# A change to a kernel

A Trainium2 kernel in Tile. Each change is traced through the code before it is run; then its result is given, and at the end why.

## The inputs

The reference program's inputs, by name, type and shape:

~~~text
x: float32 [4, 512, 256]
ctx_1024: float32 [4, 512, 256]
g_xattn: float32 [2]
g_ffn: float32 [2]
L0_xattn_wq: float32 [256, 256]
L0_xattn_bq: float32 [256]
L0_xattn_wk: float32 [256, 256]
L0_xattn_bk: float32 [256]
L0_xattn_wv: float32 [256, 256]
L0_xattn_bv: float32 [256]
L0_xattn_wo: float32 [256, 256]
L0_xattn_bo: float32 [256]
L0_xattn_pos_bias: float32 [512, 512]
L0_xattn_gamma: float32 [256]
L0_xattn_beta: float32 [256]
L0_xattn_w1: float32 [256, 1024]
L0_xattn_b1: float32 [1024]
L0_xattn_w2: float32 [1024, 256]
L0_xattn_b2: float32 [256]
L0_ffn_w_router: float32 [8, 256]
L0_ffn_w1_stack: float32 [8, 256, 256]
L0_ffn_w2_stack: float32 [8, 256, 256]
L0_ffn_ws1: float32 [512, 256]
L0_ffn_ws2: float32 [256, 512]
L1_xattn_Wq: float32 [256, 256]
L1_xattn_Wk: float32 [256, 256]
L1_xattn_Wv: float32 [256, 256]
L1_xattn_gru_wih: float32 [768, 256]
L1_xattn_gru_whh: float32 [768, 256]
L1_xattn_gru_bih: float32 [768]
L1_xattn_gru_bhh: float32 [768]
L1_xattn_slot_norm_w: float32 [256]
L1_xattn_input_norm_w: float32 [256]
L1_ffn_router_w: float32 [8, 256]
L1_ffn_gate_w: float32 [8, 256, 512]
L1_ffn_gate_b: float32 [8, 512]
L1_ffn_up_w: float32 [8, 256, 512]
L1_ffn_up_b: float32 [8, 512]
L1_ffn_down_w: float32 [8, 512, 256]
L1_ffn_down_b: float32 [8, 256]
~~~

## The kernel

This version passes the check below. Parts that the changes do not touch are left out, as marked.

~~~python
from contextlib import ExitStack
import concourse.bass as bass
import concourse.tile as tile
from concourse import mybir
from concourse.masks import make_identity
from concourse._compat import with_exitstack
FP = mybir.dt.float32
AF = mybir.ActivationFunctionType
ALU = mybir.AluOpType
AX = mybir.AxisListType
P = 128
B, T, D = 4, 512, 256
NT = T // P
ND = D // P
H = 1024
NH = H // P
E = 8
FS = 512
FF = 512
NFF = FF // P
WIN = 64
ITERS = 3
N = B * T
BLK = 256
KB = BLK // P
CAP = N
# ... lines 27 to 33 stand in the diff
FAR = 4 * N
AWAY = 4 * ROWS
I32 = mybir.dt.int32
ROW_VECS = ["bv", "bo", "gamma", "beta", "b2"]
ROW_W = len(ROW_VECS) * D + 4
COL_VECS = {
    "bq": 2, "bk": 2, "b1": NH, "snw": 2, "inw": 2, "bih": 6, "bhh": 6,
    "gate_b": E * NFF, "up_b": E * NFF,
}
COL_AT = {}
_at = 0
for _k, _n in COL_VECS.items():
    COL_AT[_k] = _at
    _at += _n
COL_W = _at
@with_exitstack
def flamingo_kernel(
    ctx: ExitStack, tc: tile.TileContext,
    x, cx, rows, cols, wqkvo, pos_bias, w1, w2,
    router0, w1_stack, w2_stack, ws1, ws2,
    wqkv1, wih, whh,
    router1, gate_w, up_w, down_w, down_b, out,
):
    nc = tc.nc
    PSUM = bass.MemoryType.PSUM
    const = ctx.enter_context(tc.tile_pool(name="const", bufs=1))
    wst = ctx.enter_context(tc.tile_pool(name="wst", bufs=5))
    small = ctx.enter_context(tc.tile_pool(name="small", bufs=4))
    ps_mm = ctx.enter_context(tc.tile_pool(name="ps_mm", bufs=4, space=PSUM))
    ps_tr = ctx.enter_context(tc.tile_pool(name="ps_tr", bufs=2, space=PSUM))
    ps_tok = ctx.enter_context(tc.tile_pool(name="ps_tok", bufs=2, space=PSUM))
    def mm_tile():
        return ps_mm.tile([P, T], FP, tag="mm", name="mm")
    def tr_tile():
        return ps_tr.tile([P, T], FP, tag="tr", name="tr")
    def tok_tile():
        return ps_tok.tile([P, 2, D], FP, tag="tok", name="tok")
    def chunked(w):
        return w.rearrange("(n p) f -> p n f", p=P)
    def load_w(name, *parts):
        n = sum(w.shape[0] // P for w in parts)
        f = parts[0].shape[1]
        t = wst.tile([P, n, f], FP, tag="w", name=name)
        at = 0
        for w in parts:
            k = w.shape[0] // P
            nc.sync.dma_start(out=t[:, at : at + k, :], in_=chunked(w))
            at += k
        return t
    xs, cs = [], []
    for b in range(B):
        xt = const.tile([P, NT, D], FP, tag=f"x{b}", name=f"x{b}")
        ct = const.tile([P, NT, D], FP, tag=f"c{b}", name=f"c{b}")
        xs.append(xt)
        cs.append(ct)
    def load_tokens(b):
        nc.sync.dma_start(out=xs[b], in_=chunked(x[b]))
        nc.sync.dma_start(out=cs[b], in_=chunked(cx[b]))
    half = NT // 2
    for g in range(2):
        part = slice(g * half, (g + 1) * half)
        nc.sync.dma_start(out=xs[0][:, part, :], in_=chunked(x[0])[:, part, :])
    nc.sync.dma_start(out=cs[0], in_=chunked(cx[0]))
    wqkvo_t = wst.tile([P, 4 * ND, D], FP, tag="w", name="wqkvo_t")
    for g in range(2):
        part = slice(g * 2 * ND, (g + 1) * 2 * ND)
        nc.sync.dma_start(out=wqkvo_t[:, part, :], in_=chunked(wqkvo)[:, part, :])
    col_t = const.tile([P, COL_W], FP, tag="cols", name="col_t")
    nc.scalar.dma_start(out=col_t, in_=cols)
    gcol = const.tile([P, 2, ND], FP, tag="gcol", name="gcol")
    row_t = const.tile([P, ROW_W], FP, tag="rows", name="row_t")
    ident = const.tile([P, P], FP, tag="ident", name="ident")
    make_identity(nc, ident)
    ones = const.tile([P, P], FP, tag="ones", name="ones")
    nc.gpsimd.memset(ones, 1.0)
# ... lines 109 to 123 left out
    def row_b(name, n=NT):
        return row(name).unsqueeze(1).to_broadcast([P, n, D])
# ... lines 126 to 149 left out
    full = iota("full", [[0, E], [BLK, E]], [P, E, E])
    slot = iota("slot", [[1, NBLK], [0, E]], [P, NBLK, E])
# ... lines 152 to 157 left out
    dram = ctx.enter_context(tc.tile_pool(name="dram", bufs=1, space=bass.MemoryType.DRAM))
    zero = const.tile([P, W1], FP, tag="zero", name="zero")
    nc.gpsimd.memset(zero, 0.0)
    sorted_x = dram.tile([ROWS, D], FP, tag="sorted_x", name="sorted_x")
    sorted_x1 = dram.tile([ROWS, W1], FP, tag="sorted_x1", name="sorted_x1")
    sorted_y = dram.tile([NBLK * BLK, D], FP, tag="sorted_y", name="sorted_y")
# ... lines 164 to 171 left out
    def clear(rows, width):
        for at, n in [(h, 1024) for h in range(0, E * CAP, 1024)] + [(E * CAP, BLK)]:
            nc.sync.dma_start(
                out=rows[at : at + n, :].rearrange("(p k) d -> p k d", p=P),
                in_=zero[:, :width].unsqueeze(1).to_broadcast([P, n // P, width]),
# ... lines 177 to 220 left out
    class Experts:
        def __init__(self, name, rows, rw, norm_eps, gate):
            self.name, self.rw, self.norm_eps, self.gate = name, rw, norm_eps, gate
            self.xs, self.ys = rows, sorted_y
# ... lines 225 to 236 left out
        def choose(self, lp):
# ... lines 238 to 243 left out
            def bc(a):
                return a.unsqueeze(2).to_broadcast(shape)
            def pick(hot, src, mx, tag):
                cand = s8(tag + "c")
                nc.vector.tensor_tensor(cand, src, bc(mx), ALU.is_equal)
                nc.vector.tensor_tensor(
                    cand, cand, rev.unsqueeze(1).to_broadcast(shape), ALU.mult
# ... lines 251 to 267 left out
            both = small.tile([P, NT + 1, E], FP, tag="both", name="both", bufs=2)
# ... lines 269 to 290 left out
            self.w.append(w)
            self.hots.append(hots)
            self.picked.append(both)
        def count(self):
# ... lines 295 to 297 left out
            for i in range(1, NT + 1):
                nc.tensor.matmul(
                    pp[:, i * E :], ones, flat[:, : (NT + 1 - i) * E],
# ... lines 301 to 303 left out
        def locate(self, pp):
            b = len(self.row)
            rows_at = small.tile([P, NT + 1, E], FP, tag="rows_at", name="rows_at", bufs=2)
            nc.vector.tensor_tensor(
                rows_at, pp.rearrange("p (a b) -> p a b", b=E),
                self.base.unsqueeze(1).to_broadcast([P, NT + 1, E]), ALU.add,
# ... lines 310 to 320 left out
            at = small.tile([P, 2 * NT], I32, tag="at", name="at", bufs=2)
            nc.vector.tensor_copy(at, row)
            self.row.append(row)
            return at
        def scatter(self, xn, at, tiles, last=False):
            for i in tiles:
                for k in range(2):
# ... lines 328 to 333 left out
                    tc.declare_no_dep(
                        ins.ins, group=self.name, reason="rows of other tokens"
                    )
                    tc.add_to_no_dep_group(self.name, ins.ins)
                    if last:
                        tc.declare_no_dep(ins.ins, group="early", reason="rows of full blocks")
# ... lines 340 to 347 left out
        def compare(self, n, op, name):
            more = small.tile([P, E, E], FP, tag="s88", name="more")
            nc.vector.tensor_tensor(more, n.unsqueeze(2).to_broadcast([P, E, E]), full, op)
            return self.sum8(more, name)
        def begun(self):
            return self.compare(self.rows_taken(), ALU.is_gt, "count")
        def upto(self, count):
            before = small.tile([P, E, E], FP, tag="s88", name="before")
            nc.vector.tensor_tensor(
                before, count.unsqueeze(1).to_broadcast([P, E, E]), upto, ALU.mult
            )
            return self.sum8(before, "ends")
        def plan(self, name, slots, ends, step, first=None):
            past = small.tile([P, NBLK, E], FP, tag="past", name="past", bufs=1)
            past = past[:, :slots, :]
            nc.vector.tensor_tensor(
                past, slot[:, :slots, :], ends.unsqueeze(1).to_broadcast([P, slots, E]), ALU.is_ge
# ... lines 365 to 367 left out
            nc.vector.tensor_tensor(
                past, past, step.unsqueeze(1).to_broadcast([P, slots, E]), ALU.mult
            )
            start = small.tile([P, NBLK], FP, tag="start", name="start", bufs=1)
# ... lines 372 to 374 left out
            if first is not None:
                nc.vector.tensor_scalar(start, start, first, None, ALU.add)
            nc.vector.tensor_scalar(start, start, float(BLK), None, ALU.mult)
            nc.vector.scalar_tensor_tensor(start, who, float(CAP), start, ALU.mult, ALU.add)
            tab = const.tile([P, 3, slots], I32, tag=f"tab{name}", name=f"tab{name}")
            nc.vector.tensor_copy(tab[:, 2, :], who)
            nc.vector.tensor_scalar(tab[:, 0, :], who, float(E - 1), None, ALU.min)
            nc.vector.tensor_scalar(tab[:, 1, :], start, float(ROWS - BLK), None, ALU.min)
            return tab, who
        def blocks(self):
            count = self.begun()
            ends = self.upto(count)
            self.tab, _ = self.plan(self.name, NBLK, ends, count)
            self.shift = shift = const.tile([P, E], FP, tag="shift", name="shift")
            nc.vector.tensor_tensor(shift, ends, count, ALU.subtract)
            nc.vector.scalar_tensor_tensor(
                shift, shift, float(BLK), region, ALU.mult, ALU.subtract
            )
        def place(self, b):
            shape = [P, 2 * NT, E]
            by = small.tile(shape, FP, tag="by", name="by", bufs=2)
            nc.vector.tensor_tensor(
                by, self.hots[b].rearrange("p k a b -> p (k a) b"),
                self.shift.unsqueeze(1).to_broadcast(shape), ALU.mult,
            )
            off = small.tile([P, 2 * NT], FP, tag="off", name="off", bufs=2)
            nc.vector.tensor_reduce(off, by, AX.X, ALU.add)
            back = const.tile([P, 2 * NT], I32, tag=f"back{b}", name=f"back{b}")
            nc.vector.tensor_tensor(back, off, self.row[b], ALU.add)
            self.back.append(back)
        def early(self):
            n = self.rows_taken()
            nc.vector.tensor_scalar(n, n, float(BLK), None, ALU.subtract)
            fulls = self.compare(n, ALU.is_ge, "count")
            ends = self.upto(fulls)
            taken = const.tile([P, E], FP, tag="taken", name="taken")
            nc.vector.tensor_tensor(taken, fulls, ends, ALU.subtract)
            nc.vector.tensor_scalar(taken, taken, float(EARLY), 0.0, ALU.add, ALU.max)
            nc.vector.tensor_tensor(taken, taken, fulls, ALU.min)
            self.taken = taken
            self.done = const.tile([P, E], FP, tag="done", name="done")
            nc.vector.scalar_tensor_tensor(
                self.done, taken, float(BLK), region, ALU.mult, ALU.add
            )
            return self.plan("early", EARLY, self.upto(taken), taken)
        def late(self):
            count = self.begun()
            left = small.tile([P, E], FP, tag="left", name="left")
            nc.vector.tensor_tensor(left, count, self.taken, ALU.subtract)
            step = small.tile([P, E], FP, tag="step", name="step")
            nc.vector.tensor_copy(step, count)
            nc.vector.tensor_tensor(
                step[:, : E - 1], step[:, : E - 1], self.taken[:, 1:], ALU.subtract
            )
            return self.plan(
                "late", NBLK - EARLY, self.upto(left), step, first=self.taken[:, 0:1]
            )
        def label_rows(self, xr, b):
            row = self.row[b]
            nc.vector.tensor_copy(xr[:, :, AT_2 + 1], row[:, :NT])
            nc.vector.tensor_tensor(
                xr[:, :, AT_DIFF + 1], row[:, NT:], row[:, :NT], ALU.subtract
            )
        def label(self, xr, b):
            hots, w = self.hots[b], self.w[b]
            nc.vector.tensor_copy(xr[:, :, AT_2], w[:, 1, :])
            nc.vector.tensor_tensor(xr[:, :, AT_DIFF], w[:, 0, :], w[:, 1, :], ALU.subtract)
            nc.vector.tensor_scalar(xr[:, :, AT_TOKEN], token, float(b * T), None, ALU.add)
            which = small.tile([P, 2, NT, E], FP, tag="which", name="which", bufs=2)
            for k in range(2):
                nc.vector.tensor_tensor(
                    which[:, k], hots[:, k], number.unsqueeze(1).to_broadcast([P, NT, E]),
                    ALU.mult,
                )
            nc.vector.tensor_reduce(xr[:, :, AT_2 + 2], which[:, 0], AX.X, ALU.add)
            second = small.tile([P, NT], FP, tag="second", name="second", bufs=2)
            nc.vector.tensor_reduce(second, which[:, 1], AX.X, ALU.add)
            nc.vector.tensor_tensor(
                xr[:, :, AT_DIFF + 2], second, xr[:, :, AT_2 + 2], ALU.subtract
            )
        def block(self, s, tab=None):
            tab = self.tab if tab is None else tab
            sp = [mybir.EngineType.SP]
            why = "a sum of eight zeros and ones, bounded by min"
            e = nc.values_load(
                tab[0:1, 0, s : s + 1], engines=sp, min_val=0, max_val=E - 1,
                skip_runtime_bounds_check_because=why,
            )
            at = nc.values_load(
                tab[0:1, 1, s : s + 1], engines=sp, min_val=0, max_val=ROWS - BLK,
# ... lines 465 to 470 stand in the diff
            return nc.sync.dma_start(out=xb, in_=self.rows(self.xs, at))
        def turn(self, pool, xb, evac=evac):
            tp = tr_tile()
            for c in range(ND):
                for k in range(KB):
                    at_c = c * BLK + k * P
                    nc.tensor.transpose(
                        tp[:, at_c : at_c + P], xb[:, k, c * P : (c + 1) * P], ident
                    )
            xT = pool.tile([P, ND, BLK], FP, tag="xT", name="xT")
            evac(xT.rearrange("p c t -> p (c t)"), tp)
            return xT
        def store(self, pool, s, op, evac=evac):
            yb = pool.tile([P, KB, D], FP, tag="yb", name="yb")
            evac(yb, op)
            nc.sync.dma_start(out=self.rows(self.ys, s * BLK), in_=yb)
        def gather(self, got, b, tiles):
            for n, i in enumerate(tiles):
                for k in range(2):
                    q = k * NT + i
                    nc.gpsimd.indirect_dma_start(
                        out=got[:, 2 * n + k, :], out_offset=None, in_=self.ys[:, :],
                        in_offset=bass.IndirectOffsetOnAxis(
                            ap=self.back[b][:, q : q + 1], axis=0
                        ),
                    )
        def combine(self, got, b, i, n):
            acc = xs[b][:, i, :]
            for k in range(2):
                nc.vector.scalar_tensor_tensor(
                    acc, got[:, 2 * n + k, :], self.w[b][:, k, i : i + 1], acc,
                    ALU.mult, ALU.add,
                )
    moe0 = Experts("moe0", sorted_x, rw0, 0.0, tg[:, 2:3])
    moe1 = Experts("moe1", sorted_x1, rw1, 1e-9, tg[:, 3:4])
    in_order = {
        mybir.EngineType.PE, mybir.EngineType.DVE, mybir.EngineType.Activation,
        mybir.EngineType.SP,
    }
    bp1 = ctx.enter_context(tc.tile_pool(name="b1", bufs=1))
    bp2 = ctx.enter_context(tc.tile_pool(name="b2", bufs=2))
    st_a = ExitStack()
    ap = st_a.enter_context(tc.tile_pool(name="a1", bufs=1))
    ap2 = st_a.enter_context(tc.tile_pool(name="a2", bufs=2))
    st_o = ExitStack()
    st_o.enter_context(tc.manual_schedule(engines=in_order))
    pw = ap.tile([P, NT, T], FP, tag="h1T", name="pw", bufs=2)
    for i in range(NT):
        js = slice(max(i - 1, 0) * P, min(i + 2, NT) * P)
        nc.sync.dma_start(out=pw[:, i, js], in_=chunked(pos_bias)[:, i, js])
    nc.sync.dma_start(out=row_t, in_=rows.partition_broadcast(P))
    load_tokens(1)
    for k, v in enumerate(("gamma", "beta")):
        i = ROW_VECS.index(v) * D
        nc.sync.dma_start(out=gcol[:, k, :], in_=rows[i : i + D].rearrange("(c p) -> p c", p=P))
    w1_t = load_w("w1_t", w1)
    w2_t = load_w("w2_t", w2)
    load_tokens(2)
    ws = wst.tile([P, 2 * ND, FS], FP, tag="w", name="ws")
    ws_t = ws[:, :ND, :]
    ws2_t = ws[:, ND:, :].rearrange("p n (m d) -> p (n m) d", d=D)
    nc.sync.dma_start(out=ws_t, in_=chunked(ws1))
    nc.sync.dma_start(out=ws2_t, in_=chunked(ws2))
    nc.sync.dma_start(out=rw0, in_=chunked(router0))
    load_tokens(3)
    nc.sync.dma_start(out=wqkv1_t, in_=chunked(wqkv1))
    nc.sync.dma_start(out=rw1, in_=chunked(router1))
    clear(sorted_x, D)
    act, dve, pool = nc.scalar.copy, nc.vector.tensor_copy, nc.gpsimd
    A = [{} for _ in range(B)]
    TILES = range(NT)
    EDGE = 2 * P
    def wq(c, o):
        return feat(wqkvo_t, c, o)
    def wk(c, o):
        return feat(wqkvo_t, ND + c, o)
    def wv(c):
        return wqkvo_t[:, 2 * ND + c, :]
    def wo(c):
        return wqkvo_t[:, 3 * ND + c, :]
    class Norm:
        def __init__(self, tag):
            self.st = small.tile([P, NT, 6], FP, tag=f"st{tag}", name="st", bufs=2)
            self.mv = small.tile([P, NT, 2], FP, tag=f"mv{tag}", name="mv", bufs=2)
            self.ve = small.tile([P, NT], FP, tag=f"ve{tag}", name="ve", bufs=2)
            self.rs = small.tile([P, NT], FP, tag=f"rs{tag}", name="rs", bufs=2)
        def stats(self, src, tiles=TILES):
            for i in tiles:
                nc.vector.bn_stats(self.st[:, i, :], src[:, i, :])
                nc.vector.bn_aggr(self.mv[:, i, :], self.st[:, i, :])
        def power(self, part=slice(0, NT)):
            nc.vector.tensor_scalar(
                self.ve[:, part], self.mv[:, part, 1], 1.0, 1e-5, ALU.mult, ALU.add
            )
            pool.tensor_tensor(self.rs[:, part], self.ve[:, part], mhalf[:, part], ALU.pow)
        def apply(self, dst, src, tiles=TILES):
            for i in tiles:
                nc.vector.tensor_scalar(
                    dst[:, i, :], src[:, i, :], self.mv[:, i, 0:1], self.rs[:, i : i + 1],
                    ALU.subtract, ALU.mult,
                )
    ew = [ap.tile([P, 3, EDGE + 2], FP, tag=f"ew{h}", name=f"ew{h}") for h in range(2)]
    base = ap.tile([P, T], FP, tag="base", name="base")
    nm = small.tile([P, NT], FP, tag="nm", name="nm")
    far = small.tile([P, NT], FP, tag="far", name="far")
    def near(i):
        return slice(max(i - 1, 0) * P, min(i + 2, NT) * P)
    def window_max():
        for i in TILES:
            js = near(i)
            at = js.start - (i - 1) * P
            pool.tensor_tensor(
                pw[:, i, js], pw[:, i, js], inside[:, at : at + js.stop - js.start], ALU.mult
            )
            nc.vector.tensor_reduce(nm[:, i : i + 1], pw[:, i, js], AX.X, ALU.max, negate=True)
    def window_exp():
        for i in TILES:
            nc.scalar.activation(
                pw[:, i, near(i)], pw[:, i, near(i)], AF.Exp, bias=nm[:, i : i + 1]
            )
        nc.scalar.activation(far, nm, AF.Exp)
    def window_turn():
        def turned(*pairs):
            tp = tr_tile()
            for k, (i, j) in enumerate(pairs):
                nc.tensor.transpose(
                    tp[:, k * P : (k + 1) * P], pw[:, i, j * P : (j + 1) * P], ident
                )
            return tp
        def both(tp):
            return tp.rearrange("p (j t) -> p j t", j=2)
        act(ew[0][:, 0:2, :EDGE], both(turned((0, 0), (1, 0), (0, 1), (1, 1))))
        dve(ew[1][:, 1:3, :EDGE], both(turned((2, 2), (3, 2), (2, 3), (3, 3))))
        tp = turned((1, 2), (2, 1))
        act(ew[0][:, 2, P:EDGE], tp[:, :P])
        act(ew[1][:, 0, :P], tp[:, P : 2 * P])
        tp = tr_tile()
        for i in TILES:
            nc.tensor.transpose(
                tp[:, i * P : (i + 1) * P], far[:, i : i + 1].to_broadcast([P, P]), ident
            )
        dve(base, tp)
    mixed = [const.tile([P, D], FP, tag=f"mix{k}", name="mixed") for k in range(3)]
    def mix_rows():
        nc.scalar.activation(tg, row_t[:, ROW_W - 4 :], AF.Tanh)
        pool.tensor_tensor(mixed[2], row("beta"), row("b2"), ALU.add)
        for k, v in enumerate(("gamma", "beta")):
            pool.tensor_scalar(mixed[k], row(v), tg[:, 0:1], None, ALU.mult)
    def spread(v):
        return v.unsqueeze(1).to_broadcast([P, NT, D])
    def in_stats(b, tiles=TILES):
# ... lines 622 to 627 left out
    def in_apply(b, tiles=TILES, eng=pool):
# ... lines 629 to 718 left out
    def attend(b, behind=()):
# ... lines 720 to 740 left out
        for fn, of in behind:
            fn(*of)
# ... lines 743 to 774 left out
    def ff_in(b, **between):
        a = A[b]
        a["h1T"] = []
        for fc in range(NH):
            if fc % 4 == 0:
                a["h1T"].append(ap.tile([P, NH // 2, T], FP, tag="h1T", name="h1T", bufs=2))
# ... lines 781 to 783 left out
            for fn, of in between.get(f"f{fc}", ()):
                fn(*of)
# ... lines 786 to 803 left out
    def out_apply(b, tiles=TILES):
# ... lines 805 to 824 left out
    def moe_turn(b):
# ... lines 826 to 828 left out
        a["lp"] = moe0.logits(a["xnT"])
    def moe_choose(b):
        moe0.choose(A[b]["lp"])
    def moe_count(b):
        A[b]["pp"] = moe0.count()
    def moe_locate(b):
        a = A[b]
        moe0.scatter(a["xn"], moe0.locate(a["pp"]), TILES)
# ... lines 837 to 840 left out
    def shared_in(b, **between):
        a = A[b]
        hs = a["hs"] = bp1.tile([P, FS // P, T], FP, tag="hs", name="hs")
        for f in range(FS // P):
# ... lines 845 to 847 left out
            for fn, of in between.get(f"f{f}", ()):
                fn(*of)
# ... lines 850 to 963 left out
    def product_turn():
        both = []
        for at in (0, ND):
# ... lines 967 to 975 left out
            both.append(w)
# ... lines 977 to 987 left out
            tp = tr_tile()
            for i in TILES:
                nc.tensor.transpose(
                    tp[:, i * P : (i + 1) * P], cs[b][:, i, c * P : (c + 1) * P], ident
                )
            if c == 0:
                nc.vector.tensor_scalar(pT[:, c, :], tp, col("inw", c), None, ALU.mult)
            else:
                nc.scalar.activation(pT[:, c, :], tp, AF.Copy, scale=col("inw", c))
        return pT
    def ctx_keys(b, pT):
        kT = kpool.tile([P, ND, T], FP, tag=f"kT{b}", name=f"kT{b}")
        for o in range(ND):
            kp = mm_tile()
            project(kp, [(feat(wkq, c, o), pT[:, c, :]) for c in range(ND)])
            if o == 0:
                nc.vector.tensor_scalar(kT[:, o, :], kp, col("snw", o), None, ALU.mult)
            else:
                nc.scalar.activation(kT[:, o, :], kp, AF.Copy, scale=col("snw", o))
        kTs.append(kT)
    def ctx_values(b, pT):
        for g in range(NT // 2):
            vp = tok_tile()
            for k in range(2):
                project(
                    vp[:, k, :],
                    [
                        (tokens(pT, c, 2 * g + k), wqkv1_t[:, 2 * ND + c, :])
                        for c in range(ND)
                    ],
                )
            (act, dve)[g](cs[b][:, 2 * g : 2 * g + 2, :], vp)
    moe_turn(3)
    moe_choose(3)
    shared_in(3)
    moe_count(3)
    moe_locate(3)
    nat = product_turn()
    shared_out(3, 0)
    moe0.blocks()
    shared_out(3, 1)
    wkq = product(*nat)
    p0 = ctx_turn(0)
    ctx_keys(0, p0)
    ctx_values(0, p0)
    class Block:
        def __init__(self, s):
            self.s = s
            e, self.at = moe0.block(s)
            self.w = wst.tile([P, 2 * ND, D], FP, tag="w", name="w0")
            for h, src in enumerate((w1_stack, w2_stack)):
                nc.sync.dma_start(
                    out=self.w[:, h * ND : (h + 1) * ND, :],
                    in_=chunked(src[bass.ds(e * D, D), :]),
                )
        def rows(self):
            self.xb = ep2.tile([P, KB, D], FP, tag="xb", name="xb")
            moe0.fetch(self.xb, self.at)
        def turn(self):
            self.xT = moe0.turn(ep2, self.xb, act)
        def up(self):
            he = self.he = ep2.tile([P, ND, BLK], FP, tag="he", name="he")
            hp = mm_tile().rearrange("p (f t) -> p f t", f=ND)
            for f in range(ND):
                project(
                    hp[:, f, :],
                    [(feat(self.w, c, f), self.xT[:, c, :]) for c in range(ND)],
                )
            relu2(bp2, he.rearrange("p f t -> p (f t)"), hp.rearrange("p f t -> p (f t)"))
        def down(self):
            op = tok_tile()
            for k in range(KB):
                project(
                    op[:, k, :],
                    [(tokens(self.he, f, k), self.w[:, ND + f, :]) for f in range(ND)],
# ... lines 1063 to 1081 stand in the diff
            ctx_norm(s // 4)
# ... lines 1083 to 1095 stand in the diff
        cp2 = st_c.enter_context(tc.tile_pool(name="c2", bufs=2))
        scale = float(D) ** -0.5
        hTs = []
        G = {}
        def c0g(b):
            if b:
                moe0.place(b)
            if b == 0:
                got = [bp1.tile([P, 2 * NT, D], FP, tag="hs", name="got")]
            else:
                pool, tag = (bp2, "xn") if b == 1 else (cp2, "xr")
                got = [pool.tile([P, NT, D], FP, tag=tag, name="got") for _ in range(2)]
            n = NT // len(got)
            for h, t in enumerate(got):
                moe0.gather(t, b, range(h * n, (h + 1) * n))
            G[b] = [(got[i // n], i % n) for i in range(NT)], Norm("0")
        def c0x(b, i):
            (got, n), norm = G[b][0][i], G[b][1]
            moe0.combine(got, b, i, n)
            norm.stats(xs[b], [i])
            if i == NT - 1:
                norm.power()
        def c0s(b):
            s0 = bp1.tile([P, NT, D], FP, tag="xnT", name="s0")
            G[b][1].apply(s0, xs[b])
            hT = cp.tile([P, ND, T], FP, tag=f"hT{b}", name=f"hT{b}")
            transpose_tokens(hT, s0)
            hTs.append(hT)
        C, S = {}, {}
        def c1a(b):
            c1a1(b)
            c1a2(b)
        def c1a1(b):
            hT = hTs[b]
            sq = const.tile([P, ND, T], FP, tag="rows", name="sq")
            nc.scalar.activation(sq, hT, AF.Square)
            nc.gpsimd.tensor_tensor(sq[:, 0, :], sq[:, 0, :], sq[:, 1, :], ALU.add)
            S[b] = sq
        def c1a2(b):
            sq = S[b]
            sp = tok_tile().rearrange("p a b -> p (a b)")[:, :NT]
            for i in range(NT):
                project(sp[:, i : i + 1], [(tokens(sq, 0, i), ones[:, 0:1])])
            rs = small.tile([P, NT], FP, tag="rs", name="rs")
            rsqrt4(rs, sp, 1.0 / D, 1e-6)
            S[b] = rs
        def c1b(b):
            hT, rs = hTs[b], S[b]
            bp = tr_tile()
            for i in range(NT):
                nc.tensor.transpose(
                    bp[:, i * P : (i + 1) * P], rs[:, i : i + 1].to_broadcast([P, P]), ident
                )
            sn = cp2.tile([P, ND, T], FP, tag="sn", name="sn")
            for c in range(ND):
                nc.vector.tensor_tensor(sn[:, c, :], hT[:, c, :], bp, ALU.mult)
            S[b] = sn
        def c1s(b):
            kT, v, sn = kTs[b], cs[b], S.pop(b)
            ex = cp2.tile([P, NT, T], FP, tag="ex", name="ex")
            vs = cp2.tile([P, NT, D + 1], FP, tag="vs", name="vs")
            def divide(j, se):
                nc.vector.reciprocal(vs[:, j, D : D + 1], se)
                nc.vector.tensor_scalar(
                    vs[:, j, 0:D], v[:, j, :], vs[:, j, D : D + 1], None, ALU.mult
                )
            sums = []
            for j in range(NT):
                scp = mm_tile()
                project(scp, [(tokens(kT, c, j), sn[:, c, :]) for c in range(ND)])
                nb = small.tile([P, 1], FP, tag="nb", name="nb")
                nc.vector.tensor_reduce(nb, scp, AX.X, ALU.max)
                nc.vector.tensor_scalar(nb, nb, -scale, None, ALU.mult)
                se = small.tile([P, 1], FP, tag="se", name="se")
                nc.scalar.activation(
                    ex[:, j, :], scp, AF.Exp, bias=nb, scale=scale, accum_out=se
                )
                sums.append(se)
# ... lines 1174 to 1179 left out
        def c1u1(b, behind=None):
            ex, vs = C[b]
            u = bp1.tile([P, NT, D], FP, tag="xnT", name="u")
            for i in range(NT):
                up = tok_tile().rearrange("p a b -> p (a b)")[:, : D + 1]
                project(up, [(tokens(ex, j, i), vs[:, j, :]) for j in range(NT)])
                rd = small.tile([P, 1], FP, tag="rd", name="rd")
                nc.vector.tensor_scalar(rd, up[:, D : D + 1], 1e-6, None, ALU.add)
                nc.vector.reciprocal(rd, rd)
                nc.scalar.activation(u[:, i, :], up[:, 0:D], AF.Copy, scale=rd)
# ... lines 1190 to 1196 left out
        def c2(b, mix=nc.gpsimd, **between):
            hT, uT = hTs[b], C.pop(b)
            xg = [(wih_t, c, uT[:, c, :]) for c in range(ND)]
            hg = [(whh_t, c, hT[:, c, :]) for c in range(ND)]
            rz = bp1.tile([P, 4, T], FP, tag="hs", name="rz")
            for g in range(4):
# ... lines 1203 to 1205 left out
                for fn, of in between.get(f"g{g}", ()):
                    fn(of)
# ... lines 1208 to 1213 left out
            for o in range(ND):
# ... lines 1215 to 1224 left out
                news.append(n)
                if o:
                    update(o - 1)
            for fn, of in between.get("end", ()):
                fn(of)
# ... lines 1230 to 1269 left out
        def d0b2(b):
            xr, xnT = R[b]
            R[b] = xr, moe1.logits(xnT)
        def d0b3(b):
            xr, lp = R[b]
            moe1.choose(lp)
            moe1.label(xr, b)
        def d0c1(b):
            R[b] = R[b][0], moe1.count()
        def d0c2(b):
            xr, pp = R[b]
            R[b] = xr, moe1.locate(pp)
            moe1.label_rows(xr, b)
        def d0c3(b, tiles=range(NT)):
            moe1.scatter(*R[b], tiles, b >= EARLY_B)
        class Job:
            def __init__(self, turn, s, plan, early):
                self.turn, self.s, self.early = turn, s, early
                self.tab, whos = plan
                self.who = whos[:, s : s + 1]
            def loads(self, rows_last=False):
                turn = self.turn
                e, self.at = moe1.block(self.s, self.tab)
                pool, tag = [(const, "x0"), (const, "x1"), (const, "x2"), (const, "rows")][turn % 4]
                self.xb = pool.tile([P, KB, W1], FP, tag=tag, name="xb")
                self.gu = wst.tile([P, 2 * ND, FF], FP, tag="w", name="gu")
                self.dn = const.tile([P, NFF, D], FP, tag=f"c{turn % 3}", name="dn")
                self.bias = cp2.tile([P, 2, NFF], FP, tag="bias", name="bias", bufs=3)
                self.db = const.tile([P, D], FP, tag=f"mix{turn % 3}", name="db")
                if not rows_last:
                    self.rows()
# ... lines 1301 to 1305 left out
                if rows_last:
                    self.rows()
# ... lines 1308 to 1313 left out
                nc.sync.dma_start(
                    out=self.db, in_=down_b[bass.ds(e, 1), :].to_broadcast([P, D])
                )
            def rows(self):
                ins = moe1.fetch(self.xb, self.at)
                if self.early:
                    tc.add_to_no_dep_group("early", ins.ins)
# ... lines 1321 to 1324 left out
            def turn_rows(self):
                self.xT = moe1.turn(cp2, self.xn, nc.scalar.copy)
            def choice1(self):
# ... lines 1328 to 1331 left out
                nc.vector.tensor_tensor(
                    val, xb[:, :, AT_DIFF : AT_DIFF + 3],
                    mine.unsqueeze(2).to_broadcast([P, KB, 3]), ALU.mult,
# ... lines 1335 to 1338 left out
                nc.vector.tensor_tensor(
                    hot, number.unsqueeze(1).to_broadcast([P, KB, E]),
                    val[:, :, 2:3].to_broadcast([P, KB, E]), ALU.is_equal,
                )
                nc.vector.tensor_tensor(
                    hot, hot, moe1.done.unsqueeze(1).to_broadcast([P, KB, E]), ALU.mult
# ... lines 1345 to 1362 left out
            def up(self, f):
                gu, bias = self.gu, self.bias
                if f == 0:
                    self.h = bp2.tile([P, NFF, BLK], FP, tag="xn", name="h")
                hp = mm_tile().rearrange("p (h t) -> p h t", h=2)
                for g in range(2):
                    project(
                        hp[:, g, :],
                        [(feat(gu, g * ND + c, f), self.xT[:, c, :]) for c in range(ND)],
                    )
                sl = bp2.tile([P, BLK], FP, tag="relu", name="sl")
                nc.scalar.activation(sl, hp[:, 0, :], AF.Silu, bias=bias[:, 0, f : f + 1])
                nc.vector.scalar_tensor_tensor(
                    self.h[:, f, :], hp[:, 1, :], bias[:, 1, f : f + 1], sl, ALU.add, ALU.mult
                )
# ... lines 1378 to 1389 left out
            def down(self, keep=True):
                both = cp2.tile([P, 2, KB, D], FP, tag="ex", name="y")
                self.y, self.z = both[:, 0], both[:, 1]
                for k in range(KB):
                    op = tok_tile()[:, 0, :]
                    project(op, [(tokens(self.h, f, k), self.dn[:, f, :]) for f in range(NFF)])
                    nc.vector.tensor_tensor(self.y[:, k, :], op, self.db, ALU.add)
                    if keep:
                        self.keep(k)
                    else:
                        self.finish(k)
            def keep(self, k):
# ... lines 1402 to 1405 left out
                if k == KB - 1:
                    nc.sync.dma_start(out=moe1.rows(results, self.at), in_=self.z)
            def finish(self, k):
# ... lines 1409 to 1418 left out
                tc.declare_no_dep(ins.ins, group="out", reason="rows of other tokens")
# ... lines 1420 to 1446 left out
        def first_loads(_):
            early = moe1.early()
            jobs.extend(Job(s, s, early, True) for s in range(EARLY))
# ... lines 1450 to 1459 left out
        d0a1(0)
        u = c1u1(2)
        d0a2(0)
        d0a3(0)
        c1u2(2, u)
        c1a1(3)
        c2(
            1, mix=nc.vector, g0=[(c1a2, 3), (d0b1, 0)], g1=[(d0b2, 0), (d0b3, 0)],
            g2=[(c1b, 3)], g3=[(d0c1, 0)],
        )
        d0c2(0)
        d0c3(0)
        c2(
            2, mix=nc.vector, g0=[(d0a1, 1), (d0a2, 1)], g1=[(d0a3, 1)], g2=[(d0b1, 1)],
            g3=[(d0b2, 1), (d0b3, 1)],
        )
        c1s(3)
        d0a1(2)
        u = c1u1(3)
        d0a2(2)
        d0c1(1)
        d0c2(1)
        d0a3(2)
        d0c3(1)
        c1u2(3, u)
        d0b1(2, act)
        d0b2(2)
        d0b3(2)
        c2(
            3, mix=nc.vector, g0=[(d0c1, 2), (d0c2, 2), (d0c3, 2)], g1=[(first_loads, 0)],
            end=[(first_norm, 0)],
        )
        jobs[0].choice1()
        jobs[0].choice2()
        last = B - 1
        late = []
        def plan_late():
            late.append(moe1.late())
            jobs.extend(Job(EARLY + s, s, late[0], False) for s in range(NBLK - EARLY))
        route = {
            (0, 4): [lambda: d0a1(last), lambda: d0a2(last)],
            (1, 1): [lambda: d0a3(last)],
            (1, 4): [lambda: d0b1(last, act)],
            (2, 0): [lambda: d0b2(last)],
            (2, 1): [lambda: d0b3(last)],
            (2, 3): [lambda: d0c1(last), lambda: d0c2(last), lambda: d0c3(last)],
            (3, 1): [plan_late],
        }
        def on_the_way(*at):
            for fn in route.get(at, ()):
                fn()
        def work(s, end, first=0):
            job = jobs[s]
            following = jobs[s + 1] if s + 1 < end else None
            if s + 2 < min(end, len(jobs)) and s + 2 != EARLY:
                jobs[s + 2].loads()
            for f in range(NFF):
                job.up(f)
                if f == 0:
                    if s > first:
                        for k in range(KB):
                            jobs[s - 1].finish(k)
                    job.gather()
                if following and f == 1:
                    following.norm()
                if following and f == 2:
                    following.choice1()
                if following and f == 3:
                    following.choice2()
                on_the_way(s, f)
                if s == EARLY - 2 and f == 3:
                    jobs[EARLY].loads(rows_last=True)
                    following = jobs[s + 1]
            if following:
# ... lines 1534 to 1547 stand in the diff
                jobs[s].loads()
            jobs[SURE].norm()
            jobs[SURE].choice1()
            jobs[SURE].choice2()
            jobs[SURE].turn_rows()
            for s in range(SURE, NBLK):
                work(s, NBLK, SURE)
    st_k.close()
def kernel(**inputs):
    import numpy as np
    import concourse.bacc as bacc
    from concourse.bass_utils import run_bass_kernel_spmd
    a = {k: np.asarray(v) for k, v in inputs.items()}
    x0 = {k[len("L0_xattn_") :]: v for k, v in a.items() if k.startswith("L0_xattn_")}
    x1 = {k[len("L1_xattn_") :]: v for k, v in a.items() if k.startswith("L1_xattn_")}
    def chunks(v):
        return v.reshape(-1, P).T
    col_src = {
        "bq": x0["bq"], "bk": x0["bk"], "b1": x0["b1"],
        "snw": x1["slot_norm_w"], "inw": x1["input_norm_w"],
        "bih": x1["gru_bih"], "bhh": x1["gru_bhh"],
        "gate_b": a["L1_ffn_gate_b"], "up_b": a["L1_ffn_up_b"],
    }
    arrays = {
        "x": a["x"],
        "cx": a["ctx_1024"],
        "rows": np.concatenate([x0[n] for n in ROW_VECS] + [a["g_xattn"], a["g_ffn"]]),
        "cols": np.concatenate([chunks(col_src[n]) for n in COL_VECS], axis=1),
        "wqkvo": np.concatenate([x0[n] for n in ("wq", "wk", "wv", "wo")], axis=0),
        "pos_bias": x0["pos_bias"],
        "w1": x0["w1"],
        "w2": x0["w2"],
        "router0": a["L0_ffn_w_router"].T,
        "w1_stack": a["L0_ffn_w1_stack"].transpose(0, 2, 1).reshape(E * D, D),
        "w2_stack": a["L0_ffn_w2_stack"].transpose(0, 2, 1).reshape(E * D, D),
        "ws1": a["L0_ffn_ws1"].T,
        "ws2": a["L0_ffn_ws2"].T,
        "wqkv1": np.concatenate([x1[n].T for n in ("Wq", "Wk", "Wv")], axis=0),
        "wih": x1["gru_wih"].T,
        "whh": x1["gru_whh"].T,
        "router1": a["L1_ffn_router_w"].T,
        "gate_w": a["L1_ffn_gate_w"],
        "up_w": a["L1_ffn_up_w"],
        "down_w": a["L1_ffn_down_w"],
        "down_b": a["L1_ffn_down_b"],
    }
    arrays = {f"in_{k}": np.ascontiguousarray(v) for k, v in arrays.items()}
    nc = bacc.Bacc("TRN2", target_bir_lowering=False, num_devices=1)
    args = [
        nc.dram_tensor(k, v.shape, mybir.dt.from_np(v.dtype), kind="ExternalInput").ap()
        for k, v in arrays.items()
    ]
    args.append(nc.dram_tensor("out", (B, T, D), FP, kind="ExternalOutput").ap())
    with tile.TileContext(nc) as tc:
        flamingo_kernel(tc, *args)
    r = run_bass_kernel_spmd(nc, [arrays], core_ids=[0])
    return r.results[0]["out"]
~~~

## The check

Each version is built for the chip and then run in the instruction-level simulator with its race detector on. The run must end, and the outputs must be finite and agree with the reference within bounds. A version can fail by a data race, a semaphore race, a deadlock, NaN or inf, wrong values, a read of memory that it has not written, or a refusal by the build. The simulator fills memory that was never written with NaN and refuses most reads of bytes that still belong to an earlier tile. Tile gives a tile its slot at its first write; tiles of one tag take their slots in the order in which the code first writes them, while other ready work may be reordered; a deadlock over slots is found when the kernel is built. The race detector takes semaphore waits and drains, with what follows from them, as order. Queue order serves between TensorE's matmuls and transposes, except in the row-tile case below; on another engine it does not order a compute instruction's write after an earlier compute instruction's read, whatever the distance. It also counts as data races, when nothing orders them, two engines on one PSUM bank and 32-partition quadrant, reads included; two matmuls from different row tiles of one tiling mode into one bank and quadrant; and two Pool instructions in which different Q7 cores both read or both write the same 16 partitions, the cores being counted from each operand's start partition. A wait on an engine's compute instruction covers its earlier compute instructions. Most reads of SBUF or PSUM bytes last written under another tensor's name are refused, padding included.

## Change 1, to the kernel above

~~~diff
--- before.py
+++ after.py
@@ -27,7 +27,7 @@
 NBLK = (2 * N - E) // BLK + E
 ROWS = E * CAP + BLK
 EARLY_B = B - 1
-SURE = NBLK - 2
+SURE0, SURE = NBLK - 4, NBLK - 2
 EARLY = -(-(2 * EARLY_B * T - E * (BLK - 1)) // BLK)
 AT_2, AT_DIFF, AT_TOKEN, AT_NORM = D, D + 3, D + 6, D + 7
 W1 = D + 9
@@ -465,6 +465,11 @@
                 skip_runtime_bounds_check_because="a region's start, bounded by min",
             )
             return e, at
+        def used(self, tab, s):
+            return nc.values_load(
+                tab[0:1, 2, s : s + 1], min_val=0, max_val=E,
+                skip_runtime_bounds_check_because="a sum of eight zeros and ones",
+            )
         def rows(self, t, at):
             return t[bass.ds(at, BLK), :].rearrange("(p k) d -> p k d", k=KB)
         def fetch(self, xb, at):
@@ -1063,19 +1068,27 @@
                 )
             moe0.store(ep2, self.s, op, dve)
     AHEAD = 3
-    blocks = [Block(s) for s in range(AHEAD)]
+    blocks = []
+    def load_block(s):
+        blocks.append(Block(s))
+        blocks[-1].rows()
+    def block(s, first, end):
+        if s + AHEAD < end:
+            load_block(s + AHEAD)
+        if s + 1 < end:
+            blocks[s + 1].turn()
+        blocks[s].up()
+        if s > first:
+            blocks[s - 1].down()
+    for s in range(AHEAD):
+        blocks.append(Block(s))
     for s in range(AHEAD):
         blocks[s].rows()
     blocks[0].turn()
-    for s in range(NBLK):
-        if s + AHEAD < NBLK:
-            blocks.append(Block(s + AHEAD))
-            blocks[-1].rows()
-        if s + 1 < NBLK:
-            blocks[s + 1].turn()
-        blocks[s].up()
-        if s:
-            blocks[s - 1].down()
+    for s in range(SURE0):
+        if s == SURE0 - 3:
+            more0 = moe0.used(moe0.tab, SURE0)
+        block(s, 0, SURE0)
         if s == 2:
             moe0.place(0)
         if s in (4, 8, 12):
@@ -1083,13 +1096,20 @@
         if s in (6, 10, 14):
             ctx_scale((s - 2) // 4)
     blocks[-1].down()
+    wih_t = load_w("wih_t", wih)
+    whh_t = load_w("whh_t", whh)
+    with tc.If(more0 < E, preferred_fallthrough_block=False):
+        for s in range(SURE0, SURE0 + AHEAD):
+            load_block(s)
+        blocks[SURE0].turn()
+        for s in range(SURE0, NBLK):
+            block(s, SURE0, NBLK)
+        blocks[-1].down()
     for b in range(1, B):
         pT = ctx_turn(b)
         ctx_keys(b, pT)
         ctx_values(b, pT)
     st_b.close()
-    wih_t = load_w("wih_t", wih)
-    whh_t = load_w("whh_t", whh)
     clear(sorted_x1, W1)
     with ExitStack() as st_c:
         cp = st_c.enter_context(tc.tile_pool(name="c1", bufs=1))
@@ -1534,14 +1554,13 @@
                 following.turn_rows()
             job.down(keep=following is not None)
             on_the_way(s, NFF)
+        more = []
         jobs[0].turn_rows()
         for s in range(SURE):
+            if s == SURE - 2:
+                more.append(moe1.used(late[0][0], SURE - EARLY))
             work(s, SURE)
-        more = nc.values_load(
-            late[0][0][0:1, 2, SURE - EARLY : SURE - EARLY + 1], min_val=0, max_val=E,
-            skip_runtime_bounds_check_because="a sum of eight zeros and ones",
-        )
-        with tc.If(more < E):
+        with tc.If(more[0] < E, preferred_fallthrough_block=False):
             for k in range(KB):
                 jobs[SURE - 1].keep(k)
             for s in (SURE, SURE + 1):
~~~

### Trace

1. Hunks in order.
   - Constants: adds `SURE0`. NBLK = 4088//256 + 8 = 23, so SURE0 = 19 and SURE = 21. EARLY = ceil(1032/256) = 5.
   - `used`: a `values_load` of `tab[0:1, 2, s]` with no engine list, so into registers of every engine.
   - Block loop: becomes `load_block` and `block(s, first, end)`. The unconditional part runs s = 0..18 and reads `more0` at s = 16. Among others, it touches tags "w", "xb", "xT", "he", "yb" and the three PSUM tags.
   - After it: `wih_t` and `whh_t` load earlier (tag "w"), then a `tc.If` holds blocks 19..22.
   - The two old weight loads after `st_b.close()` go.
   - Second expert layer: `more` is read at s = 19 instead of after the loop, and the `If` gains a keyword.

2. Loop indices.
   - The list holds 3 blocks at the start. s = 0 loads block 3, turns 1, ups 0, and does no down because `s > first` is false.
   - s = 9: loads 12, turns 10, ups 9, downs 8.
   - s = 15: 18 < 19, so it loads 18. s = 16: 19 < 19 fails. s = 18: no turn, up 18, down 17. Then `blocks[-1].down()` is block 18, since the list length is 19.
   - Inside the branch: loads 19, 20, 21 and turns 19. s = 19 loads 22, turns 20, ups 19. s = 20: turn 21, up 20, down 19. s = 21: turn 22, up 21, down 20. s = 22: up 22, down 21. The final down is block 22.
   - Each block is turned, upped and downed once. The side calls at s = 2, 4, 6, 8, 10, 12, 14 all lie below 19.

3. Can skipping lose a used block? `who` counts the experts whose `ends` is at or below the slot (`ALU.is_ge`). `tab[:, 2, :]` keeps it before the `min` with E-1. It equals 8 exactly when the slot is at or past the total, and slots after an unused one are unused too. With 4096 assignments, the used blocks number between 16 and 23. When `more0 < E` fails, block 19 and all later ones hold no row.

4. Are unwritten rows of `sorted_y` read on the skipped path?
   - `gather` names `self.ys[:, :]` but fetches rows by `self.back`, which is `off + row`, with the shift `(ends - count)*BLK - region`.
   - That maps an expert's rows into its own slots below `ends`. Rows from 19*256 up are then never indexed, so the values gathered were all stored by blocks 0..18.

5. Slots of tag "w", 5 in all.
   - Before the change the trip holds s-1, s, s+1, s+2 and s+3: five.
   - Now `wih_t` and `whh_t` come after block 18's down. They take two slots and stay held until `c2`. Blocks 19, 20 and 21 fill the other three. Block 22 is loaded in `block(19)`, with all five taken.
   - Who frees one? Block 19, whose last reader is `down(19)` at the end of `block(20)`. Suspicion: the SP queue stands at load 22 while PE needs something behind it.
   - Before `down(19)`, PE does turn 20, up 19, turn 21 and up 20. These need the rows of 20 and 21 and the weights of 19 and 20, all issued on SP before load 22 by the loop `for s in range(SURE0, SURE0 + AHEAD)`.
   - The SP store of block 19 comes behind load 22, but load 22 waits on the matmuls of `down(19)` only, and `down(19)` evacuates by DVE into a yb whose earlier stores were queued before. No cycle.

6. Does something else hold a "w" slot there? If one of `wqkv1_t` or `wkq` did, only two slots would remain. Load 21 would then wait on `down(19)`, while turn 21 precedes that down: a real cycle.
   - `wqkv1_t` is loaded by a bare `dma_start` beside `rw0` and `rw1`, into a tile declared elsewhere, where the wst weights `w1_t` and `w2_t` use `load_w`. That points away from wst without settling it.
   - The pool of `wkq` stands in lines left out. No printed line puts either in wst, so this stays a residual risk.

7. Tag "xb" in `ep2`. Its depth is not printed. If it is 2, rows(21) waits for turn 19, which needs only rows(19), and rows(22) waits for turn 20. Turn 21 needs rows(21), which follows turn 19. Each wait points at PE work ahead of the need. `he`: 19 and 20 are live together, as in the old steady state.

8. The order in `load_block` (weights, then rows) differs from the first loop, where all weights precede the rows. In the branch, rows 19 come before weights 20, which only changes SP order. `turn` reads `self.xb`, set by `rows()` in the same call.

9. `more0` and its table: `moe0.blocks()` writes `self.tab` into a const tile tagged "tabmoe0" before the block loop, and no printed line rewrites it. A register read at s = 16 is ordered after the DVE write by the tracked dependence. The value is made through `values_load` and held to the `If`. SP also loads `e` and `at` per block. The register allocator's limit is not printed, but only one more value is alive.

10. Second layer: `late` is filled by `plan_late` at route (3, 1), during `work(3)`. At s = 19 `late[0][0]` therefore exists; index 21-5 = 16 of 18 slots is legal. `more[0]` is set before the `If`. `jobs` has 23 entries from trip 3 on.

11. Waits lost or gained around the new branch. After it come `ctx_turn`, `clear(sorted_x1)` and the gathers. The gathers read `sorted_y`, which the branch may write by DMA. The branch is scheduled as one unit and the framework emits the semaphores, so a skipped body must leave counts consistent. The old `If` had little after it, so this join is newly exercised. The weights of `wih_t` are in flight across it, and their readers in `c2` wait by the same tracking. PSUM tiles inside are written and evacuated inside.

12. New operands: `tab` is I32 in SBUF, as in the old read. `preferred_fallthrough_block=False` affects only the layout of the two ways out; the builder's acceptance is not shown. Moving two [P, 2, 768] loads adds no bytes, since the tag's slot is already 8 KiB per partition and 6 KiB is needed.

13. Weighing: indices, table, skipped rows and the late list all close. The riskiest new access is block 22's weight load with `wih_t` and `whh_t` held. It closes on the three loads issued earlier and on `blocks[s - 1].down()` in trip 20. If a fault exists, a slot deadlock from an unseen holder would be met first, at the build. The expected result is a pass.

Verdict before the run: it passes the check (chance of passing: 73 in 100).

### Result

The version deadlocked.

~~~text
DeadlockException: Deadlock detected!
Tile both_5744 (needed by I-5745, InstMemset from kernel.py::269) is waiting for a slot of tag 'both' (without tag= or offset=, a tile's tag is its name) of pool 'small' (bufs=2); all of that tag's slots are held by both_5261, both_5479.
Tile w0_2923 (needed by I-2916, BassTileConditionalBlock from kernel.py::1101) is waiting for a slot of tag 'w' of pool 'wst' (bufs=5); only 2 of that tag's slots are held (by whh_t_2914, wih_t_2912), but this control-flow block can't start until as many are free as its body uses.
If the tiles on a line above must be live at the same time, raise bufs= for their tag or give some of them another tag.
  line 1620, in kernel: with tile.TileContext(nc) as tc:
~~~

## Why change 1 failed

Another version passed the same check. Against the failing version:

~~~diff
--- before.py
+++ after.py
@@ -541,6 +541,11 @@
     nc.sync.dma_start(out=wqkv1_t, in_=chunked(wqkv1))
     nc.sync.dma_start(out=rw1, in_=chunked(router1))
     clear(sorted_x, D)
+    n = (NBLK - SURE0) * BLK
+    nc.sync.dma_start(
+        out=sorted_y[SURE0 * BLK :, :].rearrange("(p k) d -> p k d", p=P),
+        in_=zero[:, :D].unsqueeze(1).to_broadcast([P, n // P, D]),
+    )
     act, dve, pool = nc.scalar.copy, nc.vector.tensor_copy, nc.gpsimd
     A = [{} for _ in range(B)]
     TILES = range(NT)
@@ -1073,8 +1078,6 @@
         blocks.append(Block(s))
         blocks[-1].rows()
     def block(s, first, end):
-        if s + AHEAD < end:
-            load_block(s + AHEAD)
         if s + 1 < end:
             blocks[s + 1].turn()
         blocks[s].up()
@@ -1088,6 +1091,8 @@
     for s in range(SURE0):
         if s == SURE0 - 3:
             more0 = moe0.used(moe0.tab, SURE0)
+        if s + AHEAD < SURE0:
+            load_block(s + AHEAD)
         block(s, 0, SURE0)
         if s == 2:
             moe0.place(0)
@@ -1096,20 +1101,22 @@
         if s in (6, 10, 14):
             ctx_scale((s - 2) // 4)
     blocks[-1].down()
-    wih_t = load_w("wih_t", wih)
-    whh_t = load_w("whh_t", whh)
     with tc.If(more0 < E, preferred_fallthrough_block=False):
         for s in range(SURE0, SURE0 + AHEAD):
             load_block(s)
         blocks[SURE0].turn()
         for s in range(SURE0, NBLK):
             block(s, SURE0, NBLK)
+            if s + AHEAD < NBLK:
+                load_block(s + AHEAD)
         blocks[-1].down()
     for b in range(1, B):
         pT = ctx_turn(b)
         ctx_keys(b, pT)
         ctx_values(b, pT)
     st_b.close()
+    wih_t = load_w("wih_t", wih)
+    whh_t = load_w("whh_t", whh)
     clear(sorted_x1, W1)
     with ExitStack() as st_c:
         cp = st_c.enter_context(tc.tile_pool(name="c1", bufs=1))
~~~

The message names the pair. `wih_t = load_w("wih_t", wih)` and `whh_t = load_w("whh_t", whh)` were moved in front of `with tc.If(more0 < E, ...)`. Their readers, `xg` and `hg` in `c2`, come after that block, so both tiles stay held across it.

Tag "w" has `bufs=5`, which leaves 5 - 2 = 3 slots. The body creates `self.w` four times, for blocks 19, 20, 21 and 22. All four are live together, because block 22 is loaded before `down` of block 19. The deciding rule comes from the message: a control-flow block "can't start until as many are free as its body uses". Four are needed and three are free. The block cannot start, and `c2`, which would free the two, comes after it.

The line about `both` is likely a consequence. The memset of line 269 stands in lines left out; if it is on Pool, which is not in `in_order`, it could run ahead, while readers of the two held `both` tiles sit behind the block.

The cure is the move of the two loads to after `st_b.close()`. With no slot held, 4 of 5 suffice. Loading block 22 after `block(19)` leaves the peak at 4, since `down` of 19 is in `block(20)`. In the original kernel the loads also stood after all the blocks, and there was no branch here.

On a chip. The build stops while the instructions are being ordered, so no program exists and nothing reaches a chip.

The trace in hindsight. Step 5 had the right tag and the right counts: two slots held, three left, four tiles in the branch. It then let block 22 wait inside the body for `down(19)` and wrote "No cycle." That assumed the body starts while a slot is missing and recycles one as straight-line code does. Step 11 itself says "The branch is scheduled as one unit", but this was never applied to the slots. Setting `bufs=5` against two tiles read only in `c2` plus four `Block` tiles in one `tc.If` shows 6 against 5.

Step 13 repeats the error by naming the three earlier loads as what closes the risk, although it did rank a slot deadlock at the build first among possible faults. Step 6 looked for an unseen third holder. The message lists only `whh_t` and `wih_t`, so none existed and none was needed.

The recounted constants (23, 19, 21, 5), the trip order and the 8 KiB slot are correct.

To carry over. When work is put inside a `tc.If` and a tag has tiles held across it that are read only later, count the slots of that tag that the body uses and add the held tiles; the sum must fit `bufs` before the block starts, even if straight-line code would free a slot part-way.
